# A change to a kernel

A Trainium2 kernel in Tile. Each change is traced through the code before it is run; then its result is given, and at the end why.

## The inputs

From the reference program:

~~~python
kernel_name = 'mk_gnn_preln_d1_gnn_r8_bad59f'
def setup_inputs(seed: int=0):
    np.random.seed(seed)
    _w = jnp.asarray
    def _rec_inputs():
        import jax
        import jax.numpy as jnp
        _gk = jax.random.key(seed)
        x = -0.0003713 + 1 * jax.random.normal(jax.random.fold_in(_gk, 1), (12500, 256), jnp.float32)
        src = jax.random.randint(jax.random.fold_in(_gk, 2), (200000,), 0, 12500, jnp.int32)
        dst = jnp.minimum((12500 * jax.random.uniform(jax.random.fold_in(_gk, 3), (200000,)) ** 2.0).astype(jnp.int32), 99999)
        _o = jnp.argsort(dst, stable=True)
        src = src[_o]
        dst = dst[_o]
        return (x, src, dst)
    x, src, dst = _rec_inputs()
    def _L0_gnn_setup():
        import jax, jax.numpy as jnp
        import numpy as np
        N, HID, HEADS = (6250, 256, 8)
        D = HID // HEADS
        E = 100000
        def _gnn_layer(x, edge_index, Wq, bq, Wk, bk, Wv, bv, Wskip, bskip, gamma, beta):
            n = x.shape[0]
            src, dst = (edge_index[0], edge_index[1])
            q = (x @ Wq + bq).reshape(n, HEADS, D)
            k = (x @ Wk + bk).reshape(n, HEADS, D)
            v = (x @ Wv + bv).reshape(n, HEADS, D)
            logits = jnp.einsum('ehd,ehd->eh', q[dst], k[src]) / jnp.sqrt(jnp.float32(D))
            seg_max = jax.ops.segment_max(logits, dst, num_segments=n)
            expv = jnp.exp(logits - seg_max[dst])
            denom = jax.ops.segment_sum(expv, dst, num_segments=n)
            attn = expv / denom[dst]
            agg = jax.ops.segment_sum(attn[:, :, None] * v[src], dst, num_segments=n)
            out = agg.reshape(n, HID) + (x @ Wskip + bskip)
            h = jax.nn.gelu(out, approximate=False)
            y = x + h
            mu = jnp.mean(y, axis=-1, keepdims=True)
            var = jnp.var(y, axis=-1, keepdims=True)
            return (y - mu) / jnp.sqrt(var + 1e-05) * gamma + beta
        key = jax.random.key(seed)
        ks = jax.random.split(key, 12)
        s = 0.02
        x = jax.random.normal(ks[0], (N, HID), dtype=jnp.float32)
        edge_index = jax.random.randint(ks[1], (2, E), 0, N, dtype=jnp.int64)
        Wq = jax.random.normal(ks[2], (HID, HID), dtype=jnp.float32) * s
        bq = jnp.zeros((HID,), dtype=jnp.float32)
        Wk = jax.random.normal(ks[3], (HID, HID), dtype=jnp.float32) * s
        bk = jnp.zeros((HID,), dtype=jnp.float32)
        Wv = jax.random.normal(ks[4], (HID, HID), dtype=jnp.float32) * s
        bv = jnp.zeros((HID,), dtype=jnp.float32)
        Wskip = jax.random.normal(ks[5], (HID, HID), dtype=jnp.float32) * s
        bskip = jnp.zeros((HID,), dtype=jnp.float32)
        gamma = jnp.ones((HID,), dtype=jnp.float32)
        beta = jnp.zeros((HID,), dtype=jnp.float32)
        return {'x': x, 'edge_index': edge_index, 'Wq': Wq, 'bq': bq, 'Wk': Wk, 'bk': bk, 'Wv': Wv, 'bv': bv, 'Wskip': Wskip, 'bskip': bskip, 'gamma': gamma, 'beta': beta}
    _L0_gnn_all = _L0_gnn_setup()
    _L0_gnn_in = {k: v for k, v in _L0_gnn_all.items() if k in ('Wq', 'bq', 'Wk', 'bk', 'Wv', 'bv', 'Wskip', 'bskip', 'gamma', 'beta')}
    del _L0_gnn_all
    return {'x': x, 'src': src, 'dst': dst, 'L0_gnn_Wq': _L0_gnn_in['Wq'], 'L0_gnn_bq': _L0_gnn_in['bq'], 'L0_gnn_Wk': _L0_gnn_in['Wk'], 'L0_gnn_bk': _L0_gnn_in['bk'], 'L0_gnn_Wv': _L0_gnn_in['Wv'], 'L0_gnn_bv': _L0_gnn_in['bv'], 'L0_gnn_Wskip': _L0_gnn_in['Wskip'], 'L0_gnn_bskip': _L0_gnn_in['bskip'], 'L0_gnn_gamma': _L0_gnn_in['gamma'], 'L0_gnn_beta': _L0_gnn_in['beta']}
~~~

## The kernel

This version passes the check below. Parts that the changes do not touch are left out, as marked.

~~~python
import math
from contextlib import ExitStack
import concourse.bass as bass
import concourse.tile as tile
from concourse import mybir
from concourse._compat import with_exitstack
from concourse.bass import ds
from concourse.masks import make_identity
F32 = mybir.dt.float32
F32R = mybir.dt.float32r
BF16 = mybir.dt.bfloat16
I32 = mybir.dt.int32
AF = mybir.ActivationFunctionType
OP = mybir.AluOpType
# ... lines 15 to 18 left out
P = 128
HEADS = 8
# ... lines 21 to 24 left out
K = 3
CH = K * P
WN = 64
NARROW = {0: 0, 2: 32, 1: 64, 3: 96}
# ... lines 29 to 35 left out
QT = 6
IN_RANGE = "every node's number in the tables made on the chip is clamped to the list of nodes"
@with_exitstack
def gnn_kernel(ctx: ExitStack, tc: tile.TileContext, x, src, dst, Wq, bq, Wk, bk, Wv, bv,
               Wskip, bskip, gamma, beta, out):
    nc = tc.nc
    N, HID = x.shape
    E = src.shape[0]
    D = HID // HEADS
    KC = HID // P
    SUMS = HEADS * (D + 1)
    KV = 2 * HID
    NBLK = N // P + 1
    NP = NBLK * P
    NB = next(n for n in (7, 6, 5, 4, 3, 2, 1) if NBLK % n == 0)
    assert HID % P == 0 and NP + P <= OFF and NBLK <= P and N > P
    dram = ctx.enter_context(tc.tile_pool(name="dram", bufs=1, space=DRAM))
    consts = ctx.enter_context(tc.tile_pool(name="consts", bufs=1))
    h_tab = dram.tile([NP, HID], F32, name="h_tab")
    kv_tab = dram.tile([NP, KV], F32, name="kv_tab")
    q_pc = dram.tile([2 * (NP + WN), HID], F32, name="q_pc")
    ident = consts.tile([P, P], F32, name="ident")
    make_identity(nc, ident)
    w_s = consts.tile([P, KC, HID], F32, name="w_s")
# ... lines 60 to 71 left out
    def pieces(b3, b, scale):
        with tc.tile_pool(name="pcs", bufs=1) as pool:
# ... lines 74 to 79 left out
            nc.vector.tensor_scalar(left[:, 0, :], left[:, 0, :], scale, None, op0=OP.mult)
# ... lines 81 to 86 left out
            nc.vector.tensor_scalar(left[:, 0, :], t[:, 0, :], own[:, 1:2], None, op0=OP.mult)
            for i in (1, 2):
                nc.vector.tensor_scalar(own[:, 1:2], own[:, 0:1], float(i), None,
                                        op0=OP.is_equal)
                nc.vector.scalar_tensor_tensor(left[:, 0, :], t[:, i, :], own[:, 1:2],
                                               left[:, 0, :], op0=OP.mult, op1=OP.add)
            for i in range(2):
                nc.vector.tensor_copy(b3[:, i, :], left[:, 0, :])
    def transposed(pool, psum, h):
        ps = psum.tile([P, KC, P], F32, name="ps_t")
        for c in range(KC):
            nc.tensor.transpose(ps[:, c, :], h[:, c * P:(c + 1) * P], ident)
        hT = pool.tile([P, KC, P], F32, name="hT")
# ... lines 100 to 110 left out
    def project():
# ... lines 112 to 119 left out
        with tc.tile_pool(name="proj_c", bufs=1) as cpool, \
                tc.tile_pool(name="proj", bufs=2) as pool, \
                tc.tile_pool(name="proj_ps", bufs=2, space=PSUM) as psum:
# ... lines 123 to 136 left out
            w_kv = cpool.tile([P, KC, 2 * HID], F32, name="w_kv")
            b_kv = cpool.tile([P, 2 * HID], F32, name="b_kv")
            w_q = cpool.tile([P, KC, HID], F32, name="w_q")
# ... lines 140 to 142 left out
            x_in.append(load(starts[1], sizes[1]))
# ... lines 144 to 147 left out
            def prepare(g):
                nonlocal last
                n = sizes[g]
                if g + 2 < len(sizes):
                    x_in.append(load(starts[g + 2], sizes[g + 2]))
# ... lines 153 to 167 left out
                last = nc.vector.scalar_tensor_tensor(nr[:, :, 0], mv[:, :, 0], -1.0, nr[:, :, 1],
                                                      op0=OP.mult, op1=OP.mult)
# ... lines 170 to 176 left out
            nc.vector.tensor_scalar(w_q, w_q, qscale, None, op0=OP.mult)
            for g, (b0, n) in enumerate(zip(starts, sizes)):
# ... lines 179 to 182 left out
                if g == 3:
# ... lines 184 to 190 left out
                    behind(nc.scalar.dma_start(q_pc[2 * NP:, :], zero), products[-1])
# ... lines 192 to 194 left out
                for b in range(n):
                    hT, turned = transposed(pool, psum, h[:, b, :])
                    ps_kv = psum.tile([P, 2 * HID], F32, name="ps_kv", bufs=3)
                    for c in range(KC):
                        ins = nc.tensor.matmul(ps_kv, hT[:, c, :], w_kv[:, c, :], start=c == 0,
                                               stop=c == KC - 1)
                    products.append(ins)
# ... lines 202 to 204 left out
                    for c in range(KC):
                        ins = nc.tensor.matmul(ps_q, hT[:, c, :], w_q[:, c, :], start=False,
                                               stop=c == KC - 1)
                    products.append(ins)
# ... lines 209 to 214 left out
                nc.sync.dma_start(q_pc[2 * b0 * P:2 * (b0 + n) * P, :]
# ... lines 216 to 220 left out
    def queries(q_tab):
        with tc.tile_pool(name="qry", bufs=2) as pool:
            for b in range(NBLK):
                t = pool.tile([P, 2, HID], F32, name="q_in")
                nc.sync.dma_start(t, q_pc[2 * b * P:2 * (b + 1) * P, :]
# ... lines 226 to 229 left out
    def finish(pool, psum, n, xt, sums, weights, h, b_s, bet, o):
# ... lines 231 to 233 left out
        nc.vector.tensor_mul(o.rearrange("p b (h d) -> p b h d", h=HEADS), sums,
                             den[:, :, :, None].to_broadcast([P, n, HEADS, D]))
        nc.gpsimd.tensor_add(o, o, b_s[:, None, :].to_broadcast([P, n, HID]))
        for b in range(n):
            hT, _ = transposed(pool, psum, h[:, b, :])
            ps = psum.tile([P, HID], F32, name="ps_s")
            for c in range(KC):
                nc.tensor.matmul(ps, hT[:, c, :], w_s[:, c, :], start=c == 0, stop=c == KC - 1)
            nc.vector.tensor_tensor(o[:, b, :], ps, o[:, b, :], op=OP.add)
        nc.scalar.activation(o, o, AF.Gelu)
# ... lines 244 to 248 left out
        nc.vector.scalar_tensor_tensor(nm, mean, -1.0, rstd, op0=OP.mult, op1=OP.mult)
# ... lines 250 to 269 left out
    near = pl.tile([6 * S, QT * P], BF16, name="near")
# ... lines 271 to 273 left out
    with tc.tile_pool(name="pln", bufs=1) as pool, tc.tile_pool(name="pln_e", bufs=1) as ep, \
            tc.tile_pool(name="pln_ps", bufs=1, space=PSUM) as psum:
        products = project()
        make_plan(tc, pool, ep, psum, src, dst, N, LEN, NST, SLACK, NT, dram, ident, flag,
# ... lines 278 to 280 left out
    with tc.If(fits > 0) as branch:
        table = dram.tile([S, NT, SUMS], F32, name="table")
        walk_streams(tc, N, HID, NST, KL, many, ident, idx, d0_row, slot_row, near, near_n, e_tab, pen_tab,
                     h_tab, kv_tab, q_pc, table, x, out, w_s, one_row, b_s3, b_o3, gam, eps)
    with branch.Else():
# ... lines 286 to 288 left out
        walk_partitions(tc, src, dst, N, NP, HID, ident, flag, q_tab, kv_tab, gtab, dram)
        with tc.tile_pool(name="gfin", bufs=2) as pool, \
                tc.tile_pool(name="gfin_c", bufs=1) as cpool, \
                tc.tile_pool(name="gfin_ps", bufs=2, space=PSUM) as psum:
# ... lines 293 to 296 left out
            for b0 in range(0, NBLK, NB):
                xt = pool.tile([P, NB, HID], F32, name="x_f")
                sums = pool.tile([P, NB, SUMS], F32, name="sums")
# ... lines 300 to 309 left out
                for t, tab, w in ((sums, gtab, SUMS), (h, h_tab, HID)):
                    nc.sync.dma_start(t, tab[b0 * P:(b0 + NB) * P, :w]
                                      .rearrange("(b p) d -> p b d", p=P))
                s4 = sums.rearrange("p b (h d) -> p b h d", h=HEADS)
# ... lines 314 to 340 left out
def make_plan(tc, pool, ep, psum, src, dst, N, LEN, NST, SLACK, NT, dram, ident, flag, idx, d0_row,
# ... lines 342 to 385 left out
    step = pool.tile([NST, 1], F32, name="step")
    nc.gpsimd.iota(step, pattern=[[0, 1]], base=0, channel_multiplier=STEP,
                   allow_small_or_imprecise_dtypes=True)
    at = pool.tile([NST, S], F32, name="at_f")
    nc.vector.tensor_scalar(at, begin[:, :S], step, None, op0=OP.add)
    at_i = pool.tile([NST, S], I32, name="at_i")
    nc.vector.tensor_copy(at_i, at)
    lim = pool.tile([NST, S], F32, name="lim")
    nc.vector.tensor_sub(lim, begin[:, 1:], at)
# ... lines 395 to 404 left out
    for s in range(S):
        ps = psum.tile([P, K, NST], F32, name="ps_i")
        for j in range(K):
            ins = nc.tensor.transpose(ps[:, j, :], sf[:, s, j * P:(j + 1) * P],
                                      ident[:NST, :NST])
# ... lines 410 to 429 left out
    line = pool.tile([1, 2, S], F32, name="line")
# ... lines 431 to 445 left out
    F = NST * S
# ... lines 447 to 455 left out
    nc.vector.tensor_scalar(lead, lead, -1.0, float(P - 1), op0=OP.mult, op1=OP.add)
# ... lines 457 to 461 left out
    nc.vector.tensor_scalar(full, done, float(P), None, op0=OP.is_ge)
# ... lines 463 to 470 left out
    one = pool.tile([1, F], F32, name="one", tag="ge_t")
    nc.vector.memset(one, 1.0)
    gvu = ep.tile([1, 3, F], F32, name="gvu", tag="hd")
    nc.vector.tensor_tensor_scan(gvu[:, 0], one, more_b, 0.0, op0=OP.mult, op1=OP.add)
    nc.vector.tensor_sub(done, done, gvu[:, 0])
    nc.vector.tensor_sub(lead, nn[:, :S], lead)
    nc.vector.scalar_tensor_tensor(gvu[:, 1].rearrange("o (t s) -> o t s", s=S), done3, float(P),
                                   lead[:, None, :].to_broadcast([1, NST, S]), op0=OP.mult,
# ... lines 479 to 497 left out
    for i in (1, 2):
        nc.vector.scalar_tensor_tensor(tmp, num, k[:, 2:3], wide[:, i], op0=OP.is_equal,
                                       op1=OP.mult)
# ... lines 501 to 507 left out
    nc.vector.scalar_tensor_tensor(k[:, 3:4], k[:, 0:1], float(P), k[:, 3:4], op0=OP.mult,
# ... lines 509 to 511 left out
    nc.vector.scalar_tensor_tensor(k[:, 6:7], k[:, 6:7], float(NT), k[:, 5:6], op0=OP.mult,
                                   op1=OP.add)
    ps = psum.tile([1, 3, P], F32, name="ps_w")
    for i in range(3):
        nc.tensor.transpose(ps[:, i, :], k[:, 5 + i:6 + i], ident)
# ... lines 517 to 522 left out
    nc.vector.tensor_scalar(due, due, FIN_RATE, None, op0=OP.mult)
# ... lines 524 to 529 left out
    slot = pool.tile([NST, CH], F32, name="slot_n")
    nc.gpsimd.iota(slot, pattern=[[1, CH]], base=0, channel_multiplier=0,
                   allow_small_or_imprecise_dtypes=True)
# ... lines 533 to 546 left out
    nc.vector.tensor_scalar(real, real, -PAD, PAD, op0=OP.mult, op1=OP.add)
# ... lines 548 to 553 left out
    nc.vector.tensor_scalar(pen[:, :, 1:CH], pen[:, :, 1:CH], BIG, -BIG, op0=OP.mult,
# ... lines 555 to 576 left out
    ps = psum.tile([2, P], F32, name="ps_w")
    nc.tensor.transpose(ps, worst, ident)
# ... lines 579 to 581 left out
    nc.tensor.transpose(ps1, both, ident[:2, :2])
# ... lines 583 to 590 left out
    nc.vector.tensor_scalar(flag[:, 0:1], w2[:, 5:6], -1.0, 1.0, op0=OP.mult, op1=OP.add)
def make_near(tc, near, near_n, late):
    nc = tc.nc
    with tc.tile_pool(name="near", bufs=1) as pool:
# ... lines 595 to 609 left out
                 (near_n[:, P:], 4, 4, WN, 1, -1)]
        for out, count, first, w, twice, base in parts:
            cols = count * w * twice
            n = pool.tile([6 * S, 2 * P], F32, name="near_m")[:, :cols]
            grp = pool.tile([6 * S, 2 * P], F32, name="near_g")[:, :cols]
            iota(n, [[0, count], [1, w], [0, twice]], base)
            if base and w == WNN:
                for s, at in NARROW.items():
                    iota(grp[:, at:at + WNN], [[0, WNN]], s)
            else:
                iota(grp, [[1, count], [0, w * twice]], first)
            low = pool.tile([6 * S, 2 * P], F32, name="near_l")[:, :cols]
            low_i = pool.tile([6 * S, 2 * P], I32, name="near_i")[:, :cols]
            sq = pool.tile([6 * S, 2 * P], F32, name="near_s")[:, :cols]
            nc.vector.tensor_mul(sq, n, n)
            nc.vector.tensor_copy(low_i, sq)
            nc.vector.tensor_scalar(low_i, low_i, 127, None, op0=OP.bitwise_and)
            nc.vector.tensor_copy(low, low_i)
            nc.vector.tensor_sub(sq, sq, low)
            nc.vector.tensor_scalar(n, n, -2.0, None, op0=OP.mult)
            acc = n
            nc.vector.tensor_scalar(acc, n, pick[:, 2:3], pick[:, 0:1], op0=OP.mult, op1=OP.add)
            nc.vector.tensor_scalar(acc, acc, pick[:, 1:2], None, op0=OP.add)
            for r, t in ((3, sq), (4, low)):
                nc.vector.scalar_tensor_tensor(acc, t, pick[:, r:r + 1], acc, op0=OP.mult,
                                               op1=OP.add)
            nc.vector.tensor_scalar(grp, grp, pf[:, 0:1], None, op0=OP.is_equal)
            nc.vector.tensor_mul(out, acc, grp)
            if base:
                ends = pool.tile([6 * S, 1], F32, name="near_e")
                nc.vector.tensor_sub(ends, pick[:, 3:4], pick[:, 5:6])
                nc.vector.tensor_scalar(out[:, ::w], grp[:, ::w], ends, None, op0=OP.mult)
def walk_streams(tc, N, HID, NST, KL, many, ident, idx, d0_row, slot_row, near, near_n, e_tab, pen_tab, h_tab,
                 kv_tab, q_pc, table, x, out, w_s, one_row, b_s3, b_o3, gam, eps):
    nc = tc.nc
    KV = kv_tab.shape[1]
    SUMS = HID + HEADS
    D = HID // HEADS
    SH = S * HEADS
    KC = HID // P
    NT = table.shape[1]
    NPAIR = slot_row.shape[1]
    tab = table.rearrange("s n d -> (s n) d")
    latest = {}
    def keep(ins):
        before = latest.get(ins.ins.engine)
        if before is not None:
            tc.add_manual_dep(ins.ins, before, mybir.DependencyInfo(
                mybir.DependencyClass.NoSync, mybir.DependencyReason.DATA), reason="kept order")
        latest[ins.ins.engine] = ins.ins.name
        return ins
    def loaded(a, most):
        return nc.values_load_multi_w_load_instructions(
            a, engines=[SP], min_val=0, max_val=most,
            skip_runtime_bounds_check_because=IN_RANGE)[1]
    class Pair:
        own, depth = "", 2
        def __init__(self, pool, m, ps_h, ps_o, keep):
            self.pool, self.m, self.ps_h, self.ps_o, self.keep = pool, m, ps_h, ps_o, keep
        def places(self):
# ... lines 670 to 679 stand in the diff
            rows = loaded(slot_row[0:1, self.m, 2:4], S * NT - P)
            for b, (node, row) in enumerate(zip(nodes, rows)):
                self.keep(nc.sync.dma_start(self.sums[:, b, :], tab[ds(row, P), :]))
                self.keep(nc.sync.dma_start(self.x[:, b, :], x[ds(node, P), :]))
                self.keep(nc.sync.dma_start(self.h[:, b, :], h_tab[ds(node, P), :]))
        def divisors(self):
            self.den = self.pool.tile([P, 2, HEADS], F32, name="den")
            self.keep(nc.vector.tensor_scalar(self.den, self.sums[:, :, :HEADS], 1e-30, None,
                                              op0=OP.max))
            self.keep(nc.vector.reciprocal(self.den, self.den))
        def turn(self):
            ps = self.ps_h()
            for b in range(2):
                for c in range(KC):
                    self.keep(nc.tensor.transpose(ps[:, b, c, :], self.h[:, b, c * P:(c + 1) * P],
                                                  ident))
            self.hT = self.pool.tile([P, 2, KC, P], F32, name="hT", bufs=1)
            self.keep(nc.scalar.copy(self.hT, ps))
        def divide(self):
            self.keep(nc.vector.tensor_mul(
                self.o.rearrange("p b (h d) -> p b h d", h=HEADS),
                self.sums[:, :, HEADS:].rearrange("p b (h d) -> p b h d", h=HEADS),
                self.den[:, :, :, None].to_broadcast([P, 2, HEADS, D])))
        def skip(self):
            self.ps = self.ps_o()
            self.keep(nc.tensor.matmul(self.ps, one_row, b_s3, start=True, stop=False,
                                       skip_group_check=True))
# ... lines 707 to 719 stand in the diff
            self.mv = self.pool.tile([P, 2, 2], F32, name="mv" + self.own, bufs=self.depth)
            for b in range(2):
                self.keep(nc.vector.bn_stats(st[:, b, :], self.g[:, b, :]))
            for b in range(2):
                self.keep(nc.vector.bn_aggr(self.mv[:, b, :], st[:, b, :]))
        def root(self):
            self.rstd = self.pool.tile([P, 2], F32, name="rstd" + self.own, bufs=self.depth)
            self.keep(nc.scalar.activation(self.rstd, self.mv[:, :, 1], AF.Sqrt, bias=eps))
        def factors(self):
            self.nm = self.pool.tile([P, 2], F32, name="nm" + self.own, bufs=self.depth)
            self.keep(nc.vector.reciprocal(self.rstd, self.rstd))
            self.keep(nc.vector.scalar_tensor_tensor(self.nm, self.mv[:, :, 0], -1.0, self.rstd,
                                                     op0=OP.mult, op1=OP.mult))
        def normal(self):
            for b in range(2):
                self.keep(nc.scalar.activation(self.g[:, b, :], self.g[:, b, :], AF.Identity,
                                               scale=self.rstd[:, b:b + 1],
                                               bias=self.nm[:, b:b + 1]))
        def shifted(self):
            self.xb = hot_ps.tile([P, 2, HID], F32, name="ps_hot")
            self.keep(nc.tensor.matmul(self.xb, one_row, b_o3, start=True, stop=False,
                                       skip_group_check=True))
            for b in range(2):
                self.keep(nc.tensor.matmul(self.xb[:, b, :], ident, self.x[:, b, :], start=False,
                                           stop=True, skip_group_check=True))
        def scale(self):
            self.keep(nc.vector.tensor_mul(self.g, self.g,
                                           gam[:, None, :].to_broadcast([P, 2, HID])))
            self.keep(nc.vector.tensor_add(self.y, self.g, self.xb))
        def store(self, b):
            if b == 0 and not self.own:
                self.nodes = loaded(slot_row[0:1, self.m, 0:2], N - P)
            self.keep(nc.sync.dma_start(out[ds(self.nodes[b], P), :], self.y[:, b, :]))
    class Last(Pair):
        own, depth = "_l", 4
        def __init__(self, pool, m, room, ps_h, ps_o, keep):
            Pair.__init__(self, pool, m, ps_h, ps_o, keep)
            self.room = room
        def places(self):
            room = self.room
            self.sums = room[:, :2 * SUMS].rearrange("p (b d) -> p b d", b=2)
            self.x = room[:, 2 * SUMS:2 * SUMS + 2 * HID].rearrange("p (b d) -> p b d", b=2)
            self.h = room[:, 2 * SUMS + 2 * HID:2 * SUMS + 4 * HID].rearrange(
                "p (b d) -> p b d", b=2)
            self.o = self.g = self.sums[:, :, HEADS:]
            self.y = self.x
        def fetch_rows(self):
            self.places()
            self.nodes = loaded(slot_row[0:1, self.m, 0:2], N - P)
            for b, node in enumerate(self.nodes):
                self.keep(nc.sync.dma_start(self.x[:, b, :], x[ds(node, P), :]))
                self.keep(nc.sync.dma_start(self.h[:, b, :], h_tab[ds(node, P), :]))
        def find_sums(self):
            self.rows = loaded(slot_row[0:1, self.m, 2:4], S * NT - P)
        def fetch_sums(self):
            for b, row in enumerate(self.rows):
                self.keep(nc.sync.dma_start(self.sums[:, b, :], tab[ds(row, P), :]))
    rest = []
    with ExitStack() as es:
        def pool_of(name, bufs, **kw):
            return es.enter_context(tc.tile_pool(name=name, bufs=bufs, **kw))
        one = pool_of("wk1", 1)
        gath = pool_of("gath", 6)
        early = pool_of("early", 3)
        hold = pool_of("hold", 2)
        hot = pool_of("hot", 2)
        work = pool_of("work", 2)
        fin = pool_of("fin", 2)
        qe_ps = pool_of("qe_ps", 2, space=PSUM)
        hot_ps = pool_of("hot_ps", 2, space=PSUM)
        xt_ps = pool_of("xt_ps", 1, space=PSUM)
        ag_ps = pool_of("ag_ps", 1, space=PSUM)
        ones = one.tile([P, 1], F32, name="ones")
        nc.vector.memset(ones, 1.0)
        low0 = one.tile([SH, 1], F32, name="low0")
        nc.vector.memset(low0, -BIG)
        wden = []
        for i in range(2):
            t = one.tile([P, S, HEADS], F32, name=f"wden{i}")
            nc.vector.memset(t, 1.0)
            wden.append(t)
        def nodes(c):
            return loaded(d0_row[0:1, c * S:(c + 1) * S], N - 1)
        dummy = one.tile([1, 2], F32, name="dummy")
        nc.vector.memset(dummy, 1.0)
        def table_of(function):
            keep(nc.scalar.activation(dummy[:, 1:2], dummy[:, 0:1], function))
        def tiles_of(c):
            return KL if c == NST - 1 else K
        step = [dict() for _ in range(NST + 3)]
        def where(s):
            return (0, NARROW[s], WNN) if s in NARROW else (s // 2 - 1, s % 2 * WN, WN)
        def prefetch(c):
            g = step[c]
            g["et"] = early.tile([6 * S, CH], BF16, name="et")
            keep(nc.sync.dma_start(g["et"], e_tab[c]))
        def penalties(c):
            g = step[c]
            g["pen"] = early.tile([P, CH + 1], F32, name="pen", bufs=2)
            keep(nc.sync.dma_start(g["pen"], bass.AP(
                tensor=pen_tab.tensor, offset=pen_tab.offset + c * 2 * S * (CH + 1),
# ... lines 821 to 831 stand in the diff
                nc.gpsimd.indirect_dma_start(
                    out=t[:, s, :], out_offset=None, in_=kv_tab[:, :],
                    in_offset=bass.IndirectOffsetOnAxis(ap=idx[:, s, j, c:c + 1], axis=0))
            step[c].setdefault("kv", []).append(t)
        def gather_next(c, j):
            if c + 2 < NST and j < tiles_of(c + 2):
                gather(c + 2, j)
        def hot_e(c, i):
            if i == 0:
                step[c]["to_e"] = hot.tile([P, QT, CH], F32R, name="to_e")
            ps = hot_ps.tile([P, S * WN], F32, name="ps_hot")
            keep(nc.tensor.matmul(ps[:, :CH], near[:, i * P:(i + 1) * P], step[c]["et"],
                                  start=True, stop=True))
            keep(nc.scalar.activation(step[c]["to_e"][:, i, :], ps[:, :CH], AF.Relu, scale=-1.0,
                                      bias=ones))
        def hot_n(c, j):
            n = near_n.shape[1]
            if j == 0:
                step[c]["to_n"] = hot.tile([P, K, n], F32, name="to_n", bufs=1)
            ps = hot_ps.tile([P, S * WN], F32, name="ps_hot")[:, :n]
            keep(nc.tensor.matmul(ps, step[c]["et"][:, j * P:(j + 1) * P], near_n, start=True,
                                  stop=True))
            keep(nc.scalar.activation(step[c]["to_n"][:, j, :], ps, AF.Relu, scale=-1.0,
                                      bias=ones))
        def spread(c, j, half):
# ... lines 857 to 873 stand in the diff
                g["L"] = work.tile([P, K, SH], F32, name="L")
            keep(nc.vector.tensor_reduce(g["L"][:, j, :].rearrange("p (s h) -> p s h", s=S),
                                         g["kv"][j][:, :, :HID].rearrange(
                                             "p s (h d) -> p s h d", h=HEADS),
                                         AX.X, OP.add))
        def turn(c, j):
            g = step[c]
            if j == 0:
                g["xt"] = xt_ps.tile([P, 512], F32, name="ps_x")
            keep(nc.tensor.transpose(g["xt"][:SH, j * P:(j + 1) * P], g["L"][:, j, :], ident))
            if j == 0:
                keep(nc.scalar.copy(g["xt"][:SH, 0:1],
                                    low0 if c == 0 else step[c - 1]["M"][:, CH - 1:]))
        def maxima(c):
            g = step[c]
            n = tiles_of(c) * P
            X, R, pen = g["xt"][:SH, :n], g["xt"][SH:, :n], g["pen"]
            M = g["M"] = work.tile([SH, CH], F32, name="M")[:, :n]
            W = g["W"] = work.tile([SH, CH], F32, name="W", bufs=1)[:, :n]
            keep(nc.vector.tensor_tensor_scan(R, pen[:SH, :n], X, -BIG, op0=OP.add, op1=OP.max))
            keep(nc.vector.tensor_tensor_scan(mirrored(M, 0, n), mirrored(pen[SH:, :], 1, n),
                                              mirrored(R, 0, n), -BIG, op0=OP.add, op1=OP.max))
            keep(nc.vector.tensor_tensor(W, X, M, op=OP.subtract))
            keep(nc.scalar.activation(W, W, AF.Exp))
        def turn_back(c):
            g = step[c]
            n = tiles_of(c)
            ps = g["xt"][:, :K * SH].rearrange("p (k n) -> p k n", k=K)
            for j in range(n):
                keep(nc.tensor.transpose(ps[:, j, :], g["W"][:, j * P:(j + 1) * P],
                                         ident[:SH, :SH]))
            g["w"] = work.tile([P, K, SH], F32, name="w", bufs=1)
            keep(nc.scalar.copy(g["w"][:, :n, :], ps[:, :n, :]))
        def weights(c):
            g = step[c]
            g["vw"] = [work.tile([P, S, SUMS], F32, name="vw", bufs=K) for _ in range(K)]
            keep(nc.scalar.copy(wden[c % 2][0:1], g["kv"][0][0:1, :, HID - HEADS:HID]))
            for j in range(1, tiles_of(c)):
                keep(nc.scalar.copy(g["vw"][j][:, :, :HEADS],
                                    g["w"][:, j, :].rearrange("p (s h) -> p s h", s=S)))
        def weigh(c, j):
            g = step[c]
            t = g["vw"][j]
            wj = g["w"][:, j, :].rearrange("p (s h) -> p s h", s=S)
            keep(nc.vector.tensor_tensor(
                t[:, :, HEADS:].rearrange("p s (h d) -> p s h d", h=HEADS),
                wj[:, :, :, None].to_broadcast([P, S, HEADS, D]),
                g["kv"][j][:, :, HID:].rearrange("p s (h d) -> p s h d", h=HEADS), op=OP.mult))
            if j == 0:
                keep(nc.vector.tensor_tensor(t[:, :, :HEADS], wj, wden[c % 2], op=OP.mult))
        def add_up(c, i, tiles=range(K)):
            g = step[c]
            streams = [s for s in range(S) if where(s)[0] == i]
            if tiles[0] == 0:
                g["ps", i] = (hot_ps.tile([P, 2 * HID], F32, name="ps_hot")
                              if i == 1 or i == 2 and c > NST - 3 else
                              ag_ps.tile([P, 2 * HID], F32, name="ps_a"))[:, :SUMS]
            ps = g["ps", i]
            for j in tiles:
                for s in streams:
                    _, at, w = where(s)
                    keep(nc.tensor.matmul(ps[at:at + w, :],
                                          g["to_n"][:, j, i * P + at:i * P + at + w],
                                          g["vw"][j][:, s, :], start=j == 0,
                                          stop=j == tiles_of(c) - 1, skip_group_check=True))
            if tiles[-1] < tiles_of(c) - 1:
                return
            if i == 0:
                g["sums"] = work.tile([P, 3, SUMS], F32, name="sums_w", bufs=1)
                g["nodes"] = nodes(c)
            keep(nc.scalar.copy(g["sums"][:, i, :], ps))
            if c + 1 < NST:
                for s in streams:
                    at = where(s)[1]
                    keep(nc.scalar.copy(step[c + 1]["kv"][0][0:1, s, HID - HEADS:],
                                        ps[at:at + 1, :]))
            for s in streams:
                _, at, w = where(s)
                keep(nc.sync.dma_start(table[s, ds(g["nodes"][s], USED[w]), :],
                                       g["sums"][at + 1:at + 1 + USED[w], i, :]))
        due = {}
        for m in range(NPAIR):
            due.setdefault(min(NST, FIN_FIRST + m * FIN_RATE // 32), []).append(m)
# ... lines 957 to 971 left out
        for i in range(QT):
            hot_e(0, i)
        for half in range(2):
            spread(0, 0, half)
        for i in range(QT):
            hot_e(1, i)
        for j in range(K - 1):
            for half in range(2):
                times(0, j, half)
                spread(0, j + 1, half)
            total(0, j)
            if j == 0:
                nc.vector.memset(step[0]["kv"][0][0:1, :, HID - HEADS:], 0.0)
# ... lines 985 to 987 left out
        def room(i):
            if i % 2 == 0:
                room.tile = gath.tile([P, S, KV], F32, name="kv").rearrange("p s d -> p (s d)")
            half = S * KV // 2
            return room.tile[:, i % 2 * half:i % 2 * half + half]
        def bank(i):
            def get():
                if i % 2 == 0:
                    banks[i // 2] = qe_ps.tile([P, 2, 2, HID], F32, name="ps_qe")
                return banks[i // 2][:, i % 2]
            return get
        def last(i):
            if i < len(rest):
                lasts.append(Last(fin, rest[i], room(i),
                                  lambda: hot_ps.tile([P, 2, KC, P], F32, name="ps_hot"),
                                  bank(i), keep))
                lasts[i].fetch_rows()
        pair = before = None
        for c in range(NST - 1):
            pair_next = None
            if c in due:
                pair_next = Pair(fin, due[c][0],
                                 lambda: hot_ps.tile([P, 2, KC, P], F32, name="ps_hot"),
                                 lambda: ag_ps.tile([P, 2 * HID], F32, name="ps_a").rearrange(
                                     "p (b d) -> p b d", b=2),
                                 keep)
            if c + 2 < NST:
                windows(c + 2)
            for half in range(2):
                times(c, K - 1, half)
                spread(c + 1, 0, half)
            total(c, K - 1)
            turn(c, K - 1)
            if c:
                weigh(c - 1, K - 1)
                gather_next(c - 1, K - 1)
            if before:
                before.factors()
                before.normal()
            if c:
                add_up(c - 1, 0, range(K - 1, K))
                add_up(c - 1, 1)
            maxima(c)
            if c:
                add_up(c - 1, 2)
            turn_back(c)
            for j in range(K):
                hot_n(c, j)
            weights(c)
            if before:
                before.shifted()
                before.scale()
                before.store(0)
            if pair:
                pair.turn()
                pair.divisors()
                pair.skip()
            for half in range(2):
                times(c + 1, 0, half)
                spread(c + 1, 1, half)
            total(c + 1, 0)
            weigh(c, 0)
            gather_next(c, 0)
# ... lines 1051 to 1060 stand in the diff
            if pair:
                pair.add()
            if pair:
                pair.gelu()
            turn(c + 1, 0)
            if c + 2 < NST:
                for i in range(QT // 2):
                    hot_e(c + 2, i)
            for half in range(2):
                times(c + 1, 1, half)
                if tiles_of(c + 1) == K:
                    spread(c + 1, K - 1, half)
            if c + 2 < NST:
                for i in range(QT // 2, QT):
                    hot_e(c + 2, i)
            total(c + 1, 1)
            turn(c + 1, 1)
            weigh(c, 1)
            gather_next(c, 1)
            add_up(c, 0, range(K - 1))
            if c + 2 < NST:
                penalties(c + 2)
            if c + 3 < NST:
                prefetch(c + 3)
            if c == NST - 2:
                weigh(c, K - 1)
                add_up(c, 0, range(K - 1, K))
                add_up(c, 1)
                if pair_next:
                    pair_next.turn()
                    pair_next.skip()
            if pair:
                table_of(AF.Sqrt)
                pair.stats()
                pair.root()
                table_of(AF.Exp)
            if c == NST - 2:
                add_up(c, 2)
            before, pair = pair, pair_next
            if c > 1:
                step[c - 2] = None
        c = NST - 1
        for j in range(tiles_of(c)):
            if tiles_of(c) == K and j < 2:
                times(c, K - 1, j)
            hot_n(c, j)
            if tiles_of(c) == K and j == 1:
                total(c, K - 1)
        if tiles_of(c) == K:
            turn(c, K - 1)
        maxima(c)
        if pair:
            table_of(AF.Gelu)
            pair.divisors()
            pair.divide()
        if before:
            before.factors()
        turn_back(c)
        weights(c)
        weigh(c, 0)
# ... lines 1121 to 1123 left out
        if before:
            before.normal()
            before.shifted()
# ... lines 1127 to 1139 left out
        if before:
            before.scale()
        for p in lasts:
            p.fetch_sums()
        if pair:
# ... lines 1145 to 1150 left out
            table_of(AF.Gelu)
# ... lines 1152 to 1154 left out
        for p in (before, pair):
            if p:
                p.store(0)
                p.store(1)
# ... lines 1159 to 1164 left out
        for i in range(len(lasts) + 2):
# ... lines 1166 to 1172 left out
            if i > 1:
                lasts[i - 2].scale()
                lasts[i - 2].store(0)
                lasts[i - 2].store(1)
        if extra:
            with tc.If(many > 0):
                for m in extra:
                    p = Pair(fin, m, lambda: hot_ps.tile([P, 2, KC, P], F32, name="ps_hot"),
# ... lines 1181 to 1185 left out
                    for b in range(2):
                        p.store(b)
def walk_partitions(tc, src, dst, N, NP, HID, ident, flag, q_tab, kv_tab, table, dram):
    nc = tc.nc
    E = src.shape[0]
    KV = kv_tab.shape[1]
    D = HID // HEADS
    SUMS = HID + HEADS
# ... lines 1194 to 1205 left out
    with tc.tile_pool(name="zero", bufs=1) as pool:
# ... lines 1207 to 1217 left out
    with tc.If(unsorted > 0):
        sort_edges(tc, src_i, dst_i, sorted_d, ident, NBLK)
    same = edge.tile([P, C], F32, name="same")
    slot = edge.tile([P, C], I32, name="slot")
    label = edge.tile([P, 2], F32, name="label")
    with tc.tile_pool(name="prep", bufs=1) as pool:
# ... lines 1224 to 1235 left out
        nc.vector.scalar_tensor_tensor(d, first, own, d, op0=OP.mult, op1=OP.add)
        nc.vector.scalar_tensor_tensor(slot[:, :C - 1], same[:, 1:], float(OFF), d[:, :C - 1],
                                       op0=OP.mult, op1=OP.add)
    PEN = []
    for i in range(2):
        pen = edge.tile([P, SC + 1], F32, name=f"pen{i}")
        nc.vector.memset(pen, -BIG)
        PEN.append(pen)
    gath = walk.enter_context(tc.tile_pool(name="gath", bufs=3))
# ... lines 1245 to 1261 left out
    for c in range(NCHUNK):
# ... lines 1263 to 1301 left out
        for j in range(T):
            t = c * T + j
            nc.vector.scalar_tensor_tensor(A[:, j + 1, :SUMS], A[:, j, :SUMS], same[:, t:t + 1],
                                           A[:, j + 1, :SUMS], op0=OP.mult, op1=OP.add)
            if t < C - 1:
# ... lines 1307 to 1312 left out
                scatters.append(s)
        prev_m, prev_a = M, A
    with tc.tile_pool(name="mrg", bufs=1) as pool, \
            tc.tile_pool(name="mrg_ps", bufs=1, space=PSUM) as psum:
# ... lines 1317 to 1325 left out
        ps = psum.tile([P, 2, P], F32, name="ps_lab")
        for j in range(2):
            nc.tensor.transpose(ps[:, j, :], label[:, j:j + 1].to_broadcast([P, P]), ident)
# ... lines 1329 to 1333 left out
        nc.vector.tensor_scalar(pen, eq, BIG, -BIG, op0=OP.mult, op1=OP.add)
        best = pool.tile([P, 2, 2, HEADS], F32, name="best")
        wide = pool.tile([P, HEADS, P], F32, name="wide")
        for j in range(2):
            mT = psum.tile([P, HEADS, P], F32, name="ps_m")
            for h in range(HEADS):
                nc.tensor.transpose(mT[:, h, :],
                                    part[j][:, SUMS + h:SUMS + h + 1].to_broadcast([P, P]), ident)
# ... lines 1342 to 1355 left out
        step = pool.tile([P, P], F32, name="step")
        nc.gpsimd.iota(step, pattern=[[-1, P]], base=0, channel_multiplier=1,
                       allow_small_or_imprecise_dtypes=True)
        nc.vector.tensor_scalar(tri[:, 0], step, 0.0, None, op0=OP.is_gt)
        nc.vector.tensor_scalar(tri[:, 1], step, 0.0, None, op0=OP.is_ge)
        prior = pool.tile([P, 2], F32, name="prior")
        before = pool.tile([P, 2, P], F32, name="before")
        for i in range(2):
            nc.vector.tensor_mul(before[:, 0], eq[:, i, 0], tri[:, i])
            nc.vector.tensor_mul(before[:, 1], eq[:, i, 1], tri[:, 0])
            nc.vector.tensor_reduce(prior[:, i:i + 1], before, AX.XY, OP.max)
        where = pool.tile([P, 2], F32, name="where")
        nc.vector.scalar_tensor_tensor(where, prior, float(OFF), label, op0=OP.mult, op1=OP.add)
# ... lines 1369 to 1382 left out
def sort_edges(tc, src_i, dst_i, sorted_d, ident, nblk):
    nc = tc.nc
    C = dst_i.shape[1]
    with tc.tile_pool(name="srt", bufs=1) as one, tc.tile_pool(name="srt2", bufs=2) as two, \
            tc.tile_pool(name="srt_ps", bufs=1, space=PSUM) as psum:
        lane = one.tile([P, P], F32, name="lane")
        nc.gpsimd.iota(lane, pattern=[[1, P]], base=0, channel_multiplier=0,
                       allow_small_or_imprecise_dtypes=True)
        step = one.tile([P, P], F32, name="s_step")
        nc.gpsimd.iota(step, pattern=[[1, P]], base=0, channel_multiplier=-1,
                       allow_small_or_imprecise_dtypes=True)
        above = one.tile([P, P], F32, name="above")
        below = one.tile([P, P], F32, name="below")
        nc.vector.tensor_scalar(above, step, 0.0, None, op0=OP.is_gt)
        nc.vector.tensor_scalar(below, step, 0.0, None, op0=OP.is_lt)
        ones = one.tile([P, P], F32, name="ones")
        nc.vector.memset(ones, 1.0)
        part = one.tile([P, C], I32, name="part")
        d = one.tile([P, C], F32, name="s_d")
        lo = one.tile([P, C], F32, name="lo")
        hi = one.tile([P, C], F32, name="hi")
# ... lines 1404 to 1408 left out
        base = one.tile([P, nblk], F32, name="base")
        nc.vector.memset(base, 0.0)
        def one_hot(i):
            col = two.tile([P, 2], F32, name="col")
            nc.vector.tensor_copy(col[:, 0:1], lo[:, ds(i, 1)])
            nc.vector.tensor_copy(col[:, 1:2], hi[:, ds(i, 1)])
# ... lines 1415 to 1426 left out
        nc.tensor.matmul(ps_a, above, base, start=True, stop=True)
        nc.tensor.matmul(ps_b, ones, base, start=True, stop=True)
        tot = one.tile([P, nblk], F32, name="tot")
        cum = one.tile([P, nblk], F32, name="cum")
        nc.vector.tensor_copy(tot, ps_b)
        nc.vector.tensor_tensor_scan(cum, ones[:, :nblk], tot, 0.0, op0=OP.mult, op1=OP.add)
        nc.vector.tensor_sub(cum, cum, tot)
        nc.vector.tensor_add(base, cum, ps_a)
        with tc.For_i(0, C, 1) as i:
            hl, hh, ps = one_hot(i)
            dcol = two.tile([P, 1], F32, name="dcol")
            nc.vector.tensor_copy(dcol, d[:, ds(i, 1)])
            ps_t = psum.tile([P, 2, P], F32, name="ps_hl")
            nc.tensor.transpose(ps_t[:, 0, :], hl, ident)
            nc.tensor.transpose(ps_t[:, 1, :], dcol.to_broadcast([P, P]), ident)
# ... lines 1442 to 1449 left out
            nc.vector.scalar_tensor_tensor(scr[:, 1], ps_t[:, 1, :], dcol, below,
                                           op0=OP.is_equal, op1=OP.mult)
            nc.vector.tensor_reduce(pos[:, 1:2], scr[:, 1], AX.X, OP.add)
            at = two.tile([P, 1], I32, name="at")
            nc.vector.tensor_add(at, pos[:, 0:1], pos[:, 1:2])
            nc.vector.tensor_add(base, base, ps)
            pair = two.tile([P, 2], I32, name="pair")
            nc.vector.tensor_copy(pair[:, 0:1], src_i[:, ds(i, 1)])
            nc.vector.tensor_copy(pair[:, 1:2], dst_i[:, ds(i, 1)])
            nc.gpsimd.indirect_dma_start(
                out=sorted_d[:, :], out_offset=bass.IndirectOffsetOnAxis(ap=at[:, :1], axis=0),
                in_=pair, in_offset=None)
        both = one.tile([P, C, 2], I32, name="both")
# ... lines 1463 to 1467 left out
def kernel(**inputs):
# ... lines 1469 to 1475 left out
    for name in _INS:
        a = _np.ascontiguousarray(inputs[name])
        arrays[f"in_{name}_dram"] = a
        args.append(nc.dram_tensor(f"in_{name}_dram", a.shape, _mybir.dt.from_np(a.dtype),
                                   kind="ExternalInput").ap())
    args.append(nc.dram_tensor("out_0_dram", inputs['x'].shape, _mybir.dt.float32,
# ... lines 1482 to 1486 left out
~~~

## The check

Each version is built for the chip and then run in the instruction-level simulator with its race detector on. The run must end, and the outputs must be finite and agree with the reference within bounds. A version can fail by a data race, a semaphore race, a deadlock, NaN or inf, wrong values, a read of memory that it has not written, or a refusal by the build. The simulator fills memory that was never written with NaN and refuses most reads of bytes that still belong to an earlier tile. Tile gives a tile its slot at its first write; tiles of one tag take their slots in the order in which the code first writes them, while other ready work may be reordered; a deadlock over slots is found when the kernel is built.

## Change 1, to the kernel above

~~~diff
--- before.py
+++ after.py
@@ -670,10 +670,7 @@
             self.sums = self.pool.tile([P, 2, SUMS], F32, name="sums")
             self.x = self.pool.tile([P, 2, HID], F32, name="x_f")
             self.h = self.pool.tile([P, 2, HID], F32, name="h")
-            self.o = self.pool.tile([P, 2, HID], F32, name="o")
-            self.g = self.sums.rearrange("p b d -> p (b d)")[:, :2 * HID].rearrange(
-                "p (b d) -> p b d", b=2)
-            self.y = self.o
+            self.o = self.g = self.y = self.sums[:, :, HEADS:]
         def fetch(self):
             self.places()
             nodes = loaded(slot_row[0:1, self.m, 0:2], N - P)
@@ -707,13 +704,12 @@
             for b in range(2):
                 for c in range(KC):
                     self.keep(nc.tensor.matmul(self.ps[:, b, :], self.hT[:, b, c, :], w_s[:, c, :],
-                                               start=False, stop=False, skip_group_check=True))
+                                               start=False, stop=c == KC - 1,
+                                               skip_group_check=True))
         def add(self):
-            for b in range(2):
-                self.keep(nc.tensor.matmul(self.ps[:, b, :], ident, self.o[:, b, :], start=False,
-                                           stop=True, skip_group_check=True))
+            self.keep(nc.vector.tensor_tensor(self.o, self.ps, self.o, op=OP.add))
         def gelu(self):
-            self.keep(nc.scalar.activation(self.g, self.ps, AF.Gelu))
+            self.keep(nc.scalar.activation(self.g, self.o, AF.Gelu))
         def stats(self):
             self.keep(nc.vector.tensor_add(self.g, self.g, self.h))
             st = self.pool.tile([P, 2, 6], F32, name="st")
@@ -821,11 +817,18 @@
                 ap=[[CH + 1, 2 * S], [0, HEADS], [1, CH + 1]])))
         def rows_of(s):
             return (s // 2, s % 2 * WN, WN) if s in NARROW else (s - 2, 0, P)
+        q_n = []
+        for i in range(2):
+            t = one.tile([P, 2, 2 * HID], F32R, name=f"q_n{i}")
+            nc.vector.memset(t.bitcast(F32), 0.0)
+            q_n.append(t)
         def windows(c):
-            qw = step[c]["qw"] = hold.tile([P, QT, HID], F32R, name="qw")
+            qw = step[c]["qw"] = hold.tile([P, QT - 2, HID], F32R, name="qw")
             for s, node in enumerate(nodes(c)):
                 i, at, w = rows_of(s)
-                keep(nc.sync.dma_start(qw[at:at + w, i, :].bitcast(F32), q_pc[ds(node * 2, w), :]))
+                t = (q_n[c % 2][at:at + w, i, s % 2 * HID:(s % 2 + 1) * HID] if s in NARROW else
+                     qw[:, i - 2, :])
+                keep(nc.sync.dma_start(t.bitcast(F32), q_pc[ds(node * 2, w), :]))
         def gather(c, j):
             t = gath.tile([P, S, KV], F32, name="kv")
             for s in range(S):
@@ -857,17 +860,18 @@
             g = step[c]
             ps = qe_ps.tile([P, 2, 2, HID], F32, name="ps_qe")
             for a in range(2):
-                for b in range(2):
-                    i, at, w = rows_of(4 * half + 2 * a + b)
-                    keep(nc.tensor.matmul(ps[:, b, a, :],
-                                          g["to_e"][at:at + w, i, j * P:(j + 1) * P],
-                                          g["qw"][at:at + w, i, :], start=True, stop=True))
+                if half == 0:
+                    keep(nc.tensor.matmul(ps[:, a], g["to_e"][:, a, j * P:(j + 1) * P],
+                                          q_n[c % 2][:, a, :], start=True, stop=True))
+                for b in range(2 * half):
+                    i = 2 * a + b
+                    keep(nc.tensor.matmul(ps[:, a, b, :], g["to_e"][:, 2 + i, j * P:(j + 1) * P],
+                                          g["qw"][:, i, :], start=True, stop=True))
             g["qe", half] = ps
         def times(c, j, half):
             g = step[c]
             k = g["kv"][j][:, 4 * half:4 * half + 4, :HID].rearrange("p (a b) d -> p a b d", a=2)
-            keep(nc.vector.tensor_tensor(k, g["qe", half].rearrange("p b a d -> p a b d"), k,
-                                         op=OP.mult))
+            keep(nc.vector.tensor_tensor(k, g["qe", half], k, op=OP.mult))
         def total(c, j):
             g = step[c]
             if j == 0:
@@ -1051,10 +1055,10 @@
             if pair:
                 table_of(AF.Gelu)
                 pair.divide()
+            if before:
+                before.store(1)
             if pair_next:
                 pair_next.fetch()
-            if before:
-                before.store(1)
             if c == NST - 2:
                 for i in range(4):
                     last(i)
~~~

### Trace

1. The hunks, in order:
- `places`: the `o` tag leaves pool `fin`, and `o`, `g` and `y` become `self.sums[:, :, HEADS:]`.
- `skip`/`add`/`gelu`: the last `w_s` matmul gets `stop`. The identity matmul becomes a VectorE add of `self.ps` and `self.o`, and Gelu reads `self.o`.
- `q_n`: two persistent F32R tiles `[P, 2, 512]` in `one`, zeroed. `qw` shrinks from 6 to 4 slices. Narrow windows go to `q_n[c % 2]`.
- `spread`/`times`: `ps_qe` is indexed `[a, b]` instead of `[b, a]`. Half 0 uses one 512-column matmul per `a`.
- Main loop: `before.store(1)` moves ahead of `pair_next.fetch()`.

2. Space. `q_n` adds 2 x 2 x 512 x 4 = 8192 bytes per partition. `qw` goes from 6 x 256 x 4 = 6144 to 4096 per slot, which over 2 slots gives back 4096. `o` was 2 x 256 x 4 = 2048 in two slots, which gives back 4096. The net is 8192 - 4096 - 4096 = 0. The pools of `walk_streams` are opened together, so the total stays what it was.

3. Do the aliases in `Pair` destroy something still needed? A row of `sums` has SUMS = 256 + 8 = 264 values. `divisors` reads columns 0:8 into `den`. `divide` reads columns 8:264 and writes the same elements, one for one. `add` reads `ps` and `o` and writes `o`. `gelu` goes from `o` to `g`, the same bytes. `stats` adds `h`, `normal` works in place, and `scale` does `g*gam`, then `y = g + xb`. Each step consumes only the preceding value, and both operands coincide exactly rather than partially. Columns 0:8 are never overwritten. `shifted` reads `self.x`, a separate tile. The values survive.

4. Is the sum the same? Before, PSUM held bias + h·w_s + ident·o, and Gelu read PSUM. Now PSUM holds bias + h·w_s, VectorE adds `o` in fp32, and Gelu reads the result. `self.ps` is `[P, 2, 256]`, as `o` is. The add has one PSUM input and one SBUF input, which respects the Trainium skill's PSUM page: at most one PSUM tensor input per VectorE instruction. The output is SBUF fp32. Closed.

5. Accumulation flags. `skip` opens the 2 KiB bank with `start=True` over both `b`. For b=0 and b=1, c=0 then c=1 follow with `start=False`, the stop now at `c == KC - 1`. No later matmul joins the group. The bank is first read in `add`, after both stops. The PSUM page says `last_mm` has no effect in hardware. `Last` gets its `ps` from `bank(i)`, one 2 KiB half of `ps_qe` each, under the same methods. The calls around lines 1145 to 1172 are left out. `add` had to follow `skip` before too, since `skip` restarts the bank.

6. Slots of `sums`: three pairs can be alive on two slots. Take pairs A, B, C created at c=f, f+1, f+2. In iteration f+2, A is `before`, B is `pair`, C is `pair_next`. C's first write to `sums` needs A's slot. A's last access is now the DMA of `before.store(1)`, since `y` lies in `sums`. In the old order C's fetch would stand ahead of A's `store(1)` on SP under `keep`, a cycle. The diff places `before.store(1)` first, so SP issues it, then waits for its completion in C's fetch. A's `scale` stands earlier still, before `pair.turn()`. No cycle remains.
 At c = NST-2 the same order applies. In the final step nothing is fetched into `fin` before the stores of `before` and `pair`; the `extra` pairs come after `for p in (before, pair)`. `x_f` and `h` of A are last read in `shifted` and in the previous iteration's `stats`, both ahead of the fetch.

7. Bank `ps_a` has one slot. In iteration c: `pair.skip()` takes it, `pair.add()` is now its last reader, and `add_up(c, 0, range(K - 1))` takes it next. Formerly Gelu on ScalarE released it, so the release is now earlier in the code. VectorE's `add` waits for TensorE's `skip`, which stands before `spread(c + 1, 1, ...)`; TensorE does not need `add` to reach it. At c = NST-2 `pair_next.skip()` follows `add_up(c, 0, range(K - 1, K))` and its evacuation. The release for that pair is in left-out lines, but `add` still cannot come after the old Gelu read it feeds.

8. Window writes. For s=0: i=0, at=0, w=64, columns 0:256. For s=1: i=0, rows 64:128, columns 256:512. s=2 and s=3 are the same at i=1. For s=4: `rows_of` gives i=2, rows 0:128, so `qw[:, 0]`; s=7 gives i=5, so `qw[:, 3]`. All four slices of `qw` are filled. The off-diagonal blocks of `q_n` are written only by the memset over the whole tile, and no DMA reaches them later. No unwritten byte is read.

9. Spread, half 0, a=0: the contraction runs over 128 rows of `to_e[:, 0, ...]`, rows 0:64 for stream 0 and rows 64:128 for stream 1. `hot_e` writes all 128 partitions, so each row is finite. Columns 0:256 receive stream 0 plus zeros; columns 256:512 receive stream 1 plus zeros. For a=1, streams 2 and 3. Half 1: a=0 gives `i` 0 and 1, `to_e` slices 2 and 3, streams 4 and 5; a=1 gives streams 6 and 7. `times` pairs `ps[:, a, b]` with `kv` entry 4*half + 2a + b in both halves. The mapping agrees.

10. Banks of `ps_qe`: `ps[:, a]` is 2 x 256 x 4 = 2048 bytes, exactly one bank, 512 columns, the allowed maximum. In half 1 two `start=True` groups share a bank, but each is a single finished matmul in disjoint columns, and the clear touches bits only. The former two row tiles (rows 0:64 and 64:128) needed separate banks; no partial row tile remains in `spread`, so that hazard is absent.

11. Can `windows(c + 2)` overwrite `q_n[c % 2]` too early? Its readers are `spread(c, 0..2)`, the last of which stands in iteration c-1 as `spread(c + 1, K - 1, half)` with that iteration's c. `windows(2)` in c=0 follows the prologue's `spread(0, 2)`. At a middle trip c=10, `spread(10, 2)` was issued in iteration 9. The readers precede in code, and Tile adds the write-after-read wait on the persistent tile. `qw` has the matching two slots. The prologue's calls of `windows` are left out; two slots of `qw` admit steps 0 and 1 only, which differ in parity.

12. Operand legality. `q_n` is written through `t.bitcast(F32)` by memset and DMA and read as F32R against F32R `to_e`; the DMA form already existed, while an F32 memset into such a tile is new. The Trainium skill does not say that it is refused. The output `ps[:, a]` is `[P, 2, 256]` while the moving operand is `[P, 512]`: equal counts of 512, different ranks. Whether a builder check compares more than counts cannot be settled from the lines, so a small refusal risk stays.

13. Weighing: no data fault, slot cycle or space growth was found. The riskiest new access is the fetch of `pair_next.sums` into the slot that `before.y` now occupies. The moved `before.store(1)` closes it. What is left is a builder objection to the F32 memset into an F32R tile or the mixed-rank matmul, neither supported by a rule. The forecast is a pass.

Verdict before the run: it passes the check (chance of passing: 85 in 100).

### Result

The version passed the check. It also gave the right result on a Trainium2 chip.

## Why change 1 passed

A near version deadlocked:

~~~text
DeadlockException: Deadlock detected!
Tile sums_6395 (needed by I-6408, InstDMACopy from kernel.py::679) is waiting for a slot of tag 'sums' (without tag= or offset=, a tile's tag is its name) of pool 'fin' (bufs=2); all of that tag's slots are held by sums_5775, sums_6070.
Tile kv_6694 (needed by I-6697, InstDMACopy from kernel.py::835) is waiting for a slot of tag 'kv' (without tag= or offset=, a tile's tag is its name) of pool 'gath' (bufs=6); all of that tag's slots are held by kv_6043, kv_6126, kv_6214, kv_6368, kv_6452, kv_6540.
If the tiles on a line above must be live at the same time, raise bufs= for their tag or give some of them another tag.
[cut]
~~~

From that version to this one:

~~~diff
--- before.py
+++ after.py
@@ -1056,8 +1056,8 @@
                 table_of(AF.Gelu)
                 pair.divide()
+            if before:
+                before.store(1)
             if pair_next:
                 pair_next.fetch()
-            if before:
-                before.store(1)
             if c == NST - 2:
                 for i in range(4):
~~~

The risk lies in `self.o = self.g = self.y = self.sums[:, :, HEADS:]`. The `sums` tag of pool `fin` has two slots, and three pairs meet in one iteration. A pair's `sums` is now live until its second output DMA, which reads `self.y`. `pair_next.fetch()` writes a third `sums`, so it needs the slot of `before`.

The line that keeps it right is `before.store(1)` placed ahead of `pair_next.fetch()`. `keep` ties each instruction to the previous one on its engine, and both DMAs are issued on SP. The store can therefore go first and free the slot.

The near version had these two calls the other way round. The fetch waited for a slot that only the store could release, while `keep` held the store behind the fetch. Its message says `sums_6395` waits with both slots held by `sums_5775` and `sums_6070`. These are likely `before` and `pair`. The waiting `kv_6694` is likely a consequence.

The rule comes from the code (`keep`, two slots) and from the message. In the version before the change, `y` was the separate tile `o`, so the same order did not hold `sums`.

The trace in hindsight. The forecast was right. Step 6 decided it: it named the third pair, the two slots and the cycle of the old order, and the near version's message confirms that cycle. Recounted: 8192 - 4096 - 4096 = 0 bytes in step 2, and 2048 bytes for `ps[:, a]` in step 10. The result settles both doubts of step 12, the F32 memset into an F32R tile and the 512-column matmul with operands of different rank. The `Last` part of step 5, the end of step 6, the release at the last iteration in step 7 and the prologue calls in step 11 rested partly on left-out lines. That the F32 memset form is "new" in step 12 could not be checked from the printed lines.

To carry over. When an output is aliased onto an input tile whose tag has fewer slots than there are overlapping owners, find the new last reader. Check that the kept order on its queue puts it before the fetch that reuses the slot.
